# A change to a kernel

A Trainium2 kernel in raw Bass. Each change is traced through the code before it is run; then its result is given, and at the end why.

## The inputs

The reference program's inputs, by name, type and shape:

~~~text
x: float32 [3327, 256]
adj: float32 [3327, 3327]
L0_gnn_W: float32 [256, 256]
L0_gnn_b: float32 [256]
L0_ffn_gate_w: float32 [256, 8]
L0_ffn_gate_b: float32 [8]
L0_ffn_w1: float32 [8, 256, 1024]
L0_ffn_b1: float32 [8, 1024]
L0_ffn_w2: float32 [8, 1024, 256]
L0_ffn_b2: float32 [8, 256]
L1_gnn_W: float32 [256, 256]
L1_gnn_b: float32 [256]
L1_ffn_ln1_g: float32 [256]
L1_ffn_ln1_b: float32 [256]
L1_ffn_ln2_g: float32 [256]
L1_ffn_ln2_b: float32 [256]
L1_ffn_wq: float32 [256, 256]
L1_ffn_bq: float32 [256]
L1_ffn_wk: float32 [256, 256]
L1_ffn_bk: float32 [256]
L1_ffn_wv: float32 [256, 256]
L1_ffn_bv: float32 [256]
L1_ffn_wo: float32 [256, 256]
L1_ffn_bo: float32 [256]
L1_ffn_router_w: float32 [256, 8]
L1_ffn_router_b: float32 [8]
L1_ffn_w1: float32 [8, 256, 1024]
L1_ffn_b1: float32 [8, 1024]
L1_ffn_w2: float32 [8, 1024, 256]
L1_ffn_b2: float32 [8, 256]
~~~

## The kernel

This version passes the check below. Parts that the changes do not touch are left out, as marked.

~~~python
import numpy as np
from contextlib import ExitStack
import concourse.bass as bass
from concourse import mybir
F32 = mybir.dt.float32
F32R = mybir.dt.float32r
BF16 = mybir.dt.bfloat16
I32 = mybir.dt.int32
ALU = mybir.AluOpType
ACT = mybir.ActivationFunctionType
AX = mybir.AxisListType
ds = bass.ds
TOKENS, D, HID, EXPERTS, HEADS = 3327, 256, 1024, 8, 8
P = 128
DK = D // HEADS
NT = -(-TOKENS // P)
NP = NT * P
# ... lines 18 to 23 left out
TOP_K = 2
# ... lines 25 to 78 left out
def normalise(nc, m, s, src, dst):
    stats, rooted, applied = s("stats"), s("var_rooted"), s("applied")
    DVE_SHARE = NT * 3 // 5
    with nc.sbuf_tensor(named("bn_st"), [P, NT, 6], F32) as st, nc.sbuf_tensor(named("bn_mv"), [P, NT, 2], F32) as mv, \
# ... lines 83 to 86 left out
        def _(dve):
            c = Count(stats)
            for k in range(NT):
                c.inc(dve.bn_stats(st[:, k, :], src[:, k, :]))
# ... lines 91 to 97 left out
            for k in range(DVE_SHARE):
                dve.tensor_scalar(dst[:, k, :], src[:, k, :], mv[:, k, 0:1], rs[:, k:k + 1], ALU.subtract, ALU.mult)
            dve.drain()
        @block.scalar
        def _(act):
# ... lines 103 to 105 left out
            for k in range(DVE_SHARE, NT):
                act.activation(dst[:, k, :], src[:, k, :], ACT.Identity, bias=nb[:, k:k + 1], scale=rs[:, k:k + 1])
            act.drain()
def transposed_products(nc, m, s, src, products, take_act, take_dve, n_psum):
    turned, copied, multiplied = s("turned"), s("copied"), s("multiplied")
    act_took, dve_took = s("act_took"), s("dve_took")
    with nc.sbuf_tensor(named("xt"), [P, 2, KT, P], F32) as xt, nc.psum_tensor(named("ps_turn"), [P, 2, 512], F32) as ps_turn, \
            nc.psum_tensor(named("ps_prod"), [P, 2, n_psum, 512], F32) as ps, nc.Block() as block:
        @block.tensor
        def _(pe):
            def turn(k):
                if k >= 2:
                    pe.wait_ge(copied, k - 1)
                for j in range(KT):
                    last = pe.transpose(ps_turn[:, k % 2, j * P:(j + 1) * P], src[:, k, j * P:(j + 1) * P], m.ident[:])
# ... lines 121 to 144 left out
                take_act(act, k, ps[:, k % 2], act_took)
            act.wait_ge(act_took, NT)
        @block.vector
        def _(dve):
            for k in range(NT):
                dve.wait_ge(multiplied, k + 1)
                take_dve(dve, k, ps[:, k % 2], act_took, dve_took)
            dve.wait_ge(dve_took, NT)
RCHUNK = 512
PIECE = 2
PIECES = NT // PIECE
PIECE_RING = 4
RAW_RING = {True: 5, False: 4}
TOGETHER = 4
X_GROUPS = [(0, 2), (2, 10), (10, 18), (18, NT)]
GOT = 4
WIDTHS = [min(RCHUNK, NP - c * RCHUNK) for c in range(-(-NP // RCHUNK))]
CHUNKS = len(WIDTHS)
PAST_END = 30
def first_tile(c):
    return min(NT, c * RCHUNK // P)
def chunk_tiles(c):
    return range(first_tile(c), first_tile(c + 1))
def piece_order():
    jobs = [(c, pc) for pc in range(PIECES) for c in range(TOGETHER)]
    jobs += [(c, pc) for c in range(TOGETHER, CHUNKS) for pc in range(PIECES)]
    ends = [jobs.index((c, PIECES - 1)) for c in range(CHUNKS)]
    turns = [ends[TOGETHER - 1] + 6 * c for c in range(CHUNKS - 1)] + ends[-1:]
    banks = [c if c < TOGETHER else c - TOGETHER & 1 for c in range(CHUNKS)]
    return jobs, ends, turns, banks
def at_positions(pairs):
    table = {}
    for position, what in pairs:
        table.setdefault(position, []).append(what)
    return lambda g: table.get(g, ())
def graph_layer(nc, m, t, s, first):
    jobs, ends, turns, banks = piece_order()
    w, dis, bias = (m.wg0, m.dis0, m.rows[:, 0, :]) if first else (m.wg1, m.dis1, m.rows[:, 1, :])
    raw_ring = RAW_RING[first]
    pairs = [(turns[c], c, k // 2, q) for c in range(CHUNKS) for q, k in enumerate(chunk_tiles(c)[::2])]
    evacuations = at_positions([(ends[c] + 4, c) for c in range(CHUNKS)])
# ... lines 186 to 205 stand in the diff
    hi_made, lo_made, used = s("hi_made"), s("lo_made"), s("pieces_used")
    evacuated, multiplied, taken, chain = s("sums_evacuated"), s("rows_multiplied"), s("rows_taken"), s("rows_added")
    x_stats, seen, seen_rooted, offset_made = s("x_stats"), s("x_seen"), s("x_rooted"), s("x_offset")
    moments, rooted, normed = s("tile_moments"), s("tile_rooted"), s("tiles_normed")
    turned, copied, produced, read = s("tiles_turned"), s("turned_copied"), s("tail_produced"), s("tail_read")
    if first:
        made, params_loaded, x_loaded = s("made"), s("params_loaded"), [s(f"x_loaded{n}") for n in range(len(X_GROUPS))]
        rows_loaded, summed, reduced = [s("rows_loaded0"), s("rows_loaded1")], s("rows_summed"), s("rows_reduced")
        clamped, clamp_rooted = s("degree_clamped"), s("clamped_rooted")
        zero_made, cleared = s("zero_made"), s("slots_cleared")
        m.pool_dma.append(cleared)
    else:
# ... lines 218 to 225 stand in the diff
        y_hi, y_lo = sb("y_hi", [P, NT, D], F32R), sb("y_lo", [P, NT, D], F32R)
        factor, offset = sb("y_factor", [P, NT]), sb("y_offset", [P, NT])
        raw = sb("adj_raw", [P, raw_ring, PIECE * RCHUNK])
        hi, lo = sb("adj_hi", [P, PIECE_RING, PIECE * RCHUNK], F32R), sb("adj_lo", [P, PIECE_RING, PIECE * RCHUNK], F32R)
        sums, tmp = sb("gnn_sums", [P, TOGETHER, KT, RCHUNK]), sb("gnn_tmp", [P, 2, D])
        y = sums[:, 1].rearrange("p j n -> p (j n)").rearrange("p (k d) -> p k d", d=D)
        xt = sb("xt", [P, 2, KT, P])
        if first:
            adj_rows = m.xhat[:].rearrange("p t d -> p (t d)").rearrange("p (r n) -> p r n", r=2)
            zeros, iota_i, deg_tmp = sb("zeros", [P, ZERO_COLS]), sb("iota_i", [P, 64], I32), sb("deg_tmp", [P, 2, NT])
        else:
            got = m.xhat
            wqk, wv = sb("wqk", [P, 2, KT, D]), m.wg0
            qk_hi, qk_lo = sb("qk_hi", [P, 2, G, P], F32R), sb("qk_lo", [P, 2, G, P], F32R)
        acc = ctx.enter_context(nc.psum_tensor(named("ps_acc"), [P, 4, KT, RCHUNK], F32))
        ps_w, ps_turn, ps_qk, ps_v = acc[:, 3, 0], acc[:, 2, 0], acc[:, 3, 1], acc[:, 2, 1]
        block = ctx.enter_context(nc.Block())
        @block.gpsimd
        def _(pool):
            if first:
                make_constants(pool, m, iota_i, made)
                pool.memset(zeros[:], 0.0).then_inc(zero_made, 1)
                pool.wait_ge(zero_made, 1)
                pool.wait_ge(used, PIECES * TOGETHER)
                done = 0
                for slots, chunks in ((m.slots0, MOE0_CHUNKS), (m.slots1, MOE1_CHUNKS)):
                    cols = chunks * CHUNK // P * D
                    view = slots[0:chunks * CHUNK, :].rearrange("(p n) d -> p (n d)", p=P)
                    for n in range(0, cols, ZERO_COLS):
                        width = min(ZERO_COLS, cols - n)
                        pool.dma_start(view[:, n:n + width], zeros[:, 0:width]).then_inc(cleared, 16)
# ... lines 257 to 266 stand in the diff
                pool.tensor_tensor(m.x[:, at, :], m.x[:, at, :], m.rows[:, 5:6, :].broadcast_to([P, at.stop - at.start, D]),
                                   ALU.add).then_inc(biased, 1)
            def store(k):
                pool.wait_ge(split, k + 1)
                for n, part in enumerate((qk_hi, qk_lo)):
                    pool.dma_start(m.qk[n, :, :, k * P:(k + 1) * P].rearrange("g p n -> p g n"), part[:, k % 2].bitcast(F32))\
                        .then_inc(qk_kept[k % 2], 16)
            for n in range(TOP_K * NT):
                if n >= GOT:
                    pool.wait_ge(added, n - GOT + 1)
# ... lines 277 to 287 stand in the diff
                pool.wait_ge(qk_kept[k], 16 * NT)
            pool.wait_ge(biased, CHUNKS)
        @block.sync
        def _(sp):
            def load_rows(i):
                if i >= 2:
                    sp.wait_ge(reduced if i % 2 else summed, i // 2)
                sp.dma_start(adj_rows[:, i % 2, :], t["adj"][i * P:(i + 1) * P, :]).then_inc(rows_loaded[i % 2], 16)
            if first:
                load_rows(0)
                load_rows(1)
            else:
# ... lines 300 to 313 stand in the diff
                act.wait_ge(rows_loaded[0], pc * 16 + 16)
                act.activation(adj_rows[:, 0, :], adj_rows[:, 0, :], ACT.Copy, accum_out=m.deg[:, 2 * pc:2 * pc + 1]).then_inc(summed, 1)
            def root_rows(pc):
                at = slice(2 * pc, 2 * pc + 2)
                act.wait_ge(seen, pc + 1)
                act.activation(m.roots[:, 0:1 + first, at], m.guarded[:, 0:1 + first, at], ACT.Sqrt).then_inc(seen_rooted, 1)
            def scale_rows(pc):
                act.wait_ge(offset_made, pc + 1)
                for k in (2 * pc, 2 * pc + 1):
                    if k >= 2 * PIECE:
                        act.wait_ge(y_lo_made, k - 2 * PIECE + 1)
                    act.activation(y[:, k % (2 * PIECE), :], m.x[:, k, :], ACT.Identity, bias=offset[:, k:k + 1],
                                   scale=factor[:, k:k + 1]).then_inc(t_made, 1)
                for k in (2 * pc, 2 * pc + 1):
                    act.wait_ge(t_made, k + 1)
                    act.activation(y_hi[:, k, :], y[:, k % (2 * PIECE), :], ACT.Copy).then_inc(y_hi_made, 1)
            def round_piece(g):
                n = PIECE * WIDTHS[jobs[g][0]]
                act.wait_ge(loaded[g % raw_ring], g // raw_ring * 16 + 16)
                if g >= PIECE_RING:
                    act.wait_ge(used, g - PIECE_RING + 1)
                act.activation(hi[:, g % PIECE_RING, 0:n], raw[:, g % raw_ring, 0:n], ACT.Copy).then_inc(hi_made, 1)
            def evacuate(c):
                n = WIDTHS[c]
                act.wait_ge(used, ends[c] + 1)
                if c >= TOGETHER:
                    act.wait_ge(multiplied, first_tile(c - TOGETHER + 1) // 2)
# ... lines 341 to 348 stand in the diff
                for k in (2 * p, 2 * p + 1):
                    act.activation(dst[:, k, :], src[:, k, :], ACT.Identity, bias=m.shift[:, k:k + 1], scale=m.roots[:, 0, k:k + 1]).then_inc(done, 1)
            def copy_turned(p):
                act.wait_ge(turned, p + 1)
                if p:
                    act.wait_ge(produced, p if first else 2 * p)
                if first:
                    act.activation(xt[:].rearrange("p a j n -> p (a j n)"), ps_turn, ACT.Copy).then_inc(copied, 1)
                    return
                both = ps_turn.rearrange("p (a j n) -> p a j n", a=2, j=KT)
                for j in range(KT):
                    last = act.activation(xt[:, :, j, :], both[:, :, j, :], ACT.Identity, bias=m.cols[:, 2 + j:3 + j], scale=m.cols[:, j:j + 1])
                last.then_inc(copied, 1)
            def take_logits(p):
                act.wait_ge(produced, p + 1)
                act.activation(m.logits[:, 2 * p:2 * p + 2, :].rearrange("p t e -> p (t e)"), ps_v[:, 0:2 * EXPERTS], ACT.Copy).then_inc(read, 1)
            def round_product(k):
                act.wait_ge(lifted, k + 1)
                if k >= 2:
                    act.wait_ge(qk_kept[k % 2], k // 2 * 32)
                act.activation(qk_hi[:, k % 2].rearrange("p g n -> p (g n)"),
                               qk_lo[:, k % 2].bitcast(F32).rearrange("p g n -> p (g n)"), ACT.Copy).then_inc(read, 1)
            def load_x(n):
                a, b = X_GROUPS[n]
                act.dma_start(m.x[:, a:b, :], t["x"][:, a:b, :]).then_inc(x_loaded[n], 16)
            if first:
                load_x(0)
                load_x(1)
                sum_rows(0)
            root_rows(0)
            scale_rows(0)
            if first:
                for dst, src in ((m.wg0, t["W0"]), (m.wg1, t["W1"]), (m.gate, t["gate"]), (m.router, t["router"]),
                                 (m.rows, t["rows"]), (m.cols, t["cols"]), (m.bias8, t["bias8"])):
                    act.dma_start(dst[:], src).then_inc(params_loaded, 16)
                load_x(2)
                load_x(3)
            for g in range(len(jobs) + PAST_END):
                if g < len(jobs):
                    c, pc = jobs[g]
                    if first and c == 0 and pc + 1 < PIECES:
                        sum_rows(pc + 1)
                    round_piece(g)
                    if c == 1 and pc + 1 < PIECES:
                        root_rows(pc + 1)
                    if c == 3 and pc + 1 < PIECES:
                        scale_rows(pc + 1)
# ... lines 396 to 401 stand in the diff
                    root(c, 0)
# ... lines 403 to 427 stand in the diff
                        last = pe.matmul(ps_w[:, i * D:(i + 1) * D], sums[:, c % TOGETHER, j, at], w[:, j, :], start=j == 0, stop=j == KT - 1)
                last.then_inc(multiplied, 1)
            def turn(p):
                if first:
                    pe.wait_ge(normed, 2 * p + 2)
                    if p == 0:
                        pe.wait_ge(made, MADE)
                else:
                    pe.wait_ge(normed2, 2 * p + 2)
                if p:
                    pe.wait_ge(copied, p)
                for i in range(2):
                    for j in range(KT):
                        last = pe.transpose(ps_turn[:, i * D + j * P:i * D + (j + 1) * P], m.xhat[:, 2 * p + i, j * P:(j + 1) * P], m.ident[:])
                last.then_inc(turned, 1)
            def produce_logits(p):
                pe.wait_ge(copied, p + 1)
                if p:
                    pe.wait_ge(read, p)
                for i in range(2):
                    for j in range(KT):
                        last = pe.matmul(ps_v[:, i * EXPERTS:(i + 1) * EXPERTS], xt[:, i, j, :], m.gate[:, j, :], start=j == 0, stop=j == KT - 1)
                last.then_inc(produced, 1)
            def produce(k):
                pe.wait_ge(copied, k // 2 + 1)
                if k == 0:
                    pe.wait_ge(wide_loaded, 48)
                if k:
                    pe.wait_ge(lifted, k)
                for g in range(G):
                    for j in range(KT):
                        pe.matmul(ps_qk[:, g * P:(g + 1) * P], wqk[:, g // HG, j, g % HG * P:(g % HG + 1) * P], xt[:, k % 2, j, :],
                                  start=j == 0, stop=j == KT - 1)
# ... lines 461 to 468 stand in the diff
                    n = PIECE * WIDTHS[c]
                    if c < TOGETHER:
                        pe.wait_ge(y_lo_made, PIECE * (pc + 1))
                    elif pc == 0:
                        pe.wait_ge(evacuated, c - TOGETHER + 1 if c < TOGETHER + 2 else c - 1)
                    pe.wait_ge(hi_made, g + 1)
                    pe.wait_ge(lo_made, g + 1)
                    for a in range(PIECE):
                        k = PIECE * pc + a
                        at = slice(a * WIDTHS[c], (a + 1) * WIDTHS[c])
                        for j in range(KT):
                            cols = slice(j * P, (j + 1) * P)
                            out = acc[:, banks[c], j, 0:WIDTHS[c]]
                            pe.matmul(out, y_hi[:, k, cols], hi[:, g % PIECE_RING, at], start=k == 0, stop=False)
                            pe.matmul(out, y_hi[:, k, cols], lo[:, g % PIECE_RING, at], start=False, stop=False)
                            last = pe.matmul(out, y_lo[:, k, cols], hi[:, g % PIECE_RING, at], start=False, stop=k == NT - 1)
                    last.then_inc(used, 1)
                for c, q, p in w_products(g):
                    times_w(c, q, p)
                for n in produced_at(g):
                    produce_logits(n) if first else produce(n)
                for p in turned_at(g):
                    turn(p)
        @block.vector
        def _(dve):
            counts = Count(x_stats)
            def combine(pc):
                for n in range(4 * pc, 4 * pc + 4):
                    k, which = n // TOP_K, n % TOP_K
                    dve.wait_ge(come[n % GOT], 16 * (n // GOT) + 16)
                    if which:
                        dve.wait_ge(added, n)
                    dve.scalar_tensor_tensor(m.x[:, k, :], got[:, n % GOT, :], m.weights[which][:, k:k + 1], m.x[:, k, :],
                                             ALU.mult, ALU.add).then_inc(added, 1)
                dve.wait_ge(added, 4 * pc + 4)
            def see_rows(pc):
                at = slice(2 * pc, 2 * pc + 2)
                if first:
                    for n, (a, _) in enumerate(X_GROUPS):
                        if a == 2 * pc:
                            dve.wait_ge(x_loaded[n], 16)
# ... lines 510 to 513 left out
                if first:
# ... lines 515 to 519 left out
                if first:
# ... lines 521 to 525 left out
            def invert_rows(pc):
                at = slice(2 * pc, 2 * pc + 2)
                both = slice(0, 1 + first)
# ... lines 529 to 532 left out
            def split_row_tile(k):
                dve.wait_ge(y_hi_made, k + 1)
                dve.tensor_tensor(y_lo[:, k, :], y[:, k % (2 * PIECE), :], y_hi[:, k, :].bitcast(F32),
                                  ALU.subtract).then_inc(y_lo_made, 1)
            def split_piece(g):
                n = PIECE * WIDTHS[jobs[g][0]]
# ... lines 539 to 541 left out
                dve.tensor_tensor(lo[:, g % PIECE_RING, 0:n], raw[:, g % raw_ring, 0:n],
                                  hi[:, g % PIECE_RING, 0:n].bitcast(F32), ALU.subtract).then_inc(lo_made, 1)
            def take(c, p):
                dve.wait_ge(multiplied, p + 1)
                if p:
                    dve.wait_ge(chain, 2 * p)
                for i, k in enumerate((2 * p, 2 * p + 1)):
                    dve.scalar_tensor_tensor(tmp[:, i, :], ps_w[:, i * D:(i + 1) * D], dis[:, k:k + 1], bias, ALU.mult, ALU.add).then_inc(taken, 1)
                for i, k in enumerate((2 * p, 2 * p + 1)):
                    dve.wait_ge(taken, k + 1)
                    if first:
                        dve.tensor_tensor(m.x[:, k, :], tmp[:, i, :], m.x[:, k, :], ALU.add).then_inc(chain, 1)
                    else:
                        dve.scalar_tensor_tensor(m.x[:, k, :], tmp[:, i, :], 0.0, m.x[:, k, :], ALU.max, ALU.add).then_inc(chain, 1)
                for k in (2 * p, 2 * p + 1):
                    dve.wait_ge(chain, k + 1)
                    counts.inc(dve.bn_stats(m.st[:, k, :], m.x[:, k, :]))
            def begin_root(c):
                at = slice(first_tile(c), first_tile(c + 1))
# ... lines 561 to 564 left out
                dve.tensor_scalar(m.guarded[:, 0, at], m.mv[:, at, 1], LN_EPS, None, ALU.add).then_inc(moments, 1)
            def end_root(c, n):
                at = slice(first_tile(c), first_tile(c + 1))
                inverse_root(dve, counts, rooted, n, m.roots[:, 0, at], m.guarded[:, 0, at], m.shift[:, at])
                dve.scalar_tensor_tensor(m.shift[:, at], m.mv[:, at, 0], -1.0, m.roots[:, 0, at], ALU.mult, ALU.mult).then_inc(scaled, 1)
            def lift_product(k):
                dve.wait_ge(produced, k + 1)
                dve.tensor_tensor(m.xhat[:, k, :], ps_v[:, 0:D], m.rows[:, 4, :], ALU.add)
                if k >= 2:
                    dve.wait_ge(qk_kept[k % 2], k // 2 * 32)
                dve.tensor_tensor(qk_lo[:, k % 2].bitcast(F32), ps_qk.rearrange("p (g n) -> p g n", n=P),
                                  m.cols[:, 4:4 + G].rearrange("p (g a) -> p g a", a=1).broadcast_to([P, G, P]), ALU.add).then_inc(lifted, 1)
            def split_product(k):
                dve.wait_ge(read, k + 1)
                dve.tensor_tensor(qk_lo[:, k % 2], qk_lo[:, k % 2].bitcast(F32), qk_hi[:, k % 2].bitcast(F32), ALU.subtract).then_inc(split, 1)
            see_rows(0)
            invert_rows(0)
            for k in range(PIECE):
                split_row_tile(k)
            for g in range(len(jobs) + PAST_END):
                if g < len(jobs):
                    c, pc = jobs[g]
                    split_piece(g)
                    if pc + 1 < PIECES:
                        if c == 0:
                            see_rows(pc + 1)
                        elif c == 2:
                            invert_rows(pc + 1)
                        elif c == 3:
                            for k in (2 * pc + 2, 2 * pc + 3):
                                split_row_tile(k)
                    if first and g == ends[3]:
                        dve.tensor_scalar(deg_tmp[:, 0, :], m.deg[:], 1e-34, None, ALU.max).then_inc(clamped, 1)
                        inverse_root(dve, counts, clamp_rooted, 1, m.dis1[:], deg_tmp[:, 0, :], deg_tmp[:, 1, :])
                        counts.inc(dve.tensor_scalar(deg_tmp[:, 1, :], m.deg[:], 0.0, None, ALU.is_gt))
                        counts.settle(dve)
                        counts.inc(dve.tensor_tensor(m.dis1[:], m.dis1[:], deg_tmp[:, 1, :], ALU.mult))
                for c, p in takes(g):
                    take(c, p)
                if not first:
                    for k in split_at(g):
                        split_product(k)
                    for k in taken_at(g):
                        lift_product(k)
# ... lines 609 to 615 stand in the diff
                        for k in chunk_tiles(c):
# ... lines 617 to 623 stand in the diff
    c_act, c_dve, c_pe = s("route_exp"), s("route_dve"), s("route_sums")
    with ExitStack() as ctx:
        def sb(name, shape, dt=F32):
            return ctx.enter_context(nc.sbuf_tensor(named("rt_" + name), shape, dt))
        hots = [sb(f"choice{k}", [P, NT, EXPERTS]) for k in range(top)]
        prob, key, mask = sb("prob", [P, NT, EXPERTS]), sb("key", [P, NT, EXPERTS]), sb("mask", [P, NT, EXPERTS])
        rank, best, total = sb("rank", [P, NT, EXPERTS]), sb("best", [P, NT]), sb("total", [P, NT])
        carry = sb("carry", [P, NT + 1, EXPERTS])
        steps, full = sb("steps", [P, EXPERTS, NCH]), sb("full", [P, EXPERTS])
        ends, base = sb("ends", [P, EXPERTS + 1]), sb("base", [P, EXPERTS])
        fine = sb("fine", [P, NT])
        mask_at = []
        owner, owner_f = sb("owner", [P, chunks, EXPERTS]), sb("owner_f", [P, chunks])
        ps = ctx.enter_context(nc.psum_tensor(named("ps_rank"), [P, 2, 512], F32))
        block = ctx.enter_context(nc.Block())
        W = NT * EXPERTS
        rounds = 1 if capacity is None else 2
        def over_experts(a):
            return a.rearrange("p (t a) -> p t a", a=1).broadcast_to([P, NT, EXPERTS])
        def by_expert(a):
            return a.rearrange("p (a e) -> p a e", a=1).broadcast_to([P, NT, EXPERTS])
        @block.vector
        def _(dve):
            c = Count(c_dve)
            def do(ins):
                c.inc(ins)
                c.settle(dve)
            up = m.iota[:, 1:EXPERTS + 1]
            do(dve.tensor_tensor(mask[:], m.logits[:], by_expert(bias), ALU.add))
            do(dve.tensor_reduce(best[:], mask[:], AX.X, ALU.max))
            do(dve.tensor_tensor(key[:], mask[:], over_experts(best[:]), ALU.subtract))
            dve.wait_ge(c_act, 1)
            do(dve.tensor_reduce(total[:], prob[:], AX.X, ALU.add))
            do(dve.reciprocal(total[:], total[:]))
            do(dve.tensor_tensor(prob[:], prob[:], over_experts(total[:]), ALU.mult))
            def first_of(values, hot):
                do(dve.tensor_reduce(best[:], values[:], AX.X, ALU.max))
                do(dve.tensor_tensor(key[:], values[:], over_experts(best[:]), ALU.is_equal))
                do(dve.tensor_tensor(key[:], key[:], by_expert(m.falling[:]), ALU.mult))
                do(dve.tensor_reduce(total[:], key[:], AX.X, ALU.max))
                do(dve.tensor_tensor(hot[:], key[:], over_experts(total[:]), ALU.is_equal))
            do(dve.tensor_scalar(m.falling[:], m.iota[:, 0:EXPERTS], -1.0, float(EXPERTS), ALU.mult, ALU.add))
# ... lines 666 to 707 left out
            for n, (hot, (put, get)) in enumerate(zip(rows_of, slot_sets)):
# ... lines 709 to 740 left out
def expert_layers(nc, m, t, s, layer, chunks, slots, results):
    loaded = [s("expert_loaded0"), s("expert_loaded1")]
# ... lines 743 to 752 left out
    with ExitStack() as ctx:
# ... lines 754 to 772 left out
        def _(sp):
            with sp.Fori(0, chunks // 2) as i:
                for k in range(2):
                    n = i * 2 + k
                    sp.wait_ge(weights_lo, n * 2 + 2)
                    e = sp.value_load(m.owner[0:1, ds(n, 1)], min_val=0, max_val=EXPERTS - 1)
                    sp.dma_start(rows[:, k], slots[ds(i * 2 * CHUNK + k * CHUNK, CHUNK), :].rearrange("(a p) d -> p a d", p=P)).then_inc(loaded[k], 16)
                    for dst, src in ((w[:, k, 0, :], w1_d), (w[:, k, 1, :], w2_d)):
                        sp.dma_start(dst, src[ds(e, 1)].rearrange("a p n -> (a p) n")).then_inc(loaded[k], 16)
                    sp.wait_ge(out_made, n + 1)
                    for dst, src in ((b1[:, k, :], b1_d), (b2[:, k, :], b2_d)):
                        sp.dma_start(dst, src[ds(e, 1)].rearrange("a p n -> (a p) n")).then_inc(bias_loaded[k], 16)
        def arrived(eng, n, k):
            eng.wait_ge(loaded[k], n * 24 + (48 - 24 * k))
        @block.tensor
        def _(pe):
# ... lines 789 to 799 left out
            def one(n, k, has_next):
                pe.wait_ge(rows_lo, n + 1)
                pe.wait_ge(weights_lo, n * 2 + 5)
                for h in range(HT):
                    pe.wait_ge(gelu_made, n * HT + (h + 1))
                    for j in range(KT):
                        at = slice(j * HID + h * P, j * HID + (h + 1) * P)
# ... lines 807 to 813 left out
                for h in range(HT):
                    if h % 2 == 0:
                        pe.wait_ge(hidden_lo, n * PAIRS + (PAIRS + h // 2 + 1))
                    for a in range(TT):
                        at, rows_at = slice(h * D, (h + 1) * D), slice(a * P, (a + 1) * P)
# ... lines 819 to 843 left out
        def _(dve):
# ... lines 845 to 856 left out
            def one(n, k, has_next):
                dve.wait_ge(out_ps, n + 1)
                for q in range(PAIRS):
                    two = slice(2 * q, 2 * q + 2)
# ... lines 861 to 884 left out
def mixture_gather(nc, m, s, results, gets, weights, x):
    RING = 4
    come = [s(f"row_come{k}") for k in range(RING)]
    added = s("row_added")
    with nc.sbuf_tensor(named("got"), [P, RING, D], F32) as got, nc.Block() as block:
        jobs = [(k, c) for k in range(NT) for c in range(len(gets))]
        @block.gpsimd
        def _(pool):
            for n, (k, c) in enumerate(jobs):
                if n >= RING:
                    pool.wait_ge(added, n - RING + 1)
                pool.indirect_dma_start(out=got[:, n % RING, :], out_offset=None, in_=results,
                                        in_offset=bass.IndirectOffsetOnAxis(gets[c][:, k:k + 1], 0)).then_inc(come[n % RING], 16)
        @block.vector
        def _(dve):
            for n, (k, c) in enumerate(jobs):
                dve.wait_ge(come[n % RING], 16 * (n // RING) + 16)
# ... lines 902 to 905 left out
            dve.wait_ge(added, len(jobs))
def gate_logits(nc, m, s, src, w):
# ... lines 908 to 915 left out
    transposed_products(nc, m, s, src, products, take_act, take_dve, 1)
def mixture(nc, m, t, s, layer, src, bias, capacity, chunks, slots, results, x, idle_pool=None):
    n_rows = TOP_K if capacity is None else 1
    with ExitStack() as ctx:
        puts = [ctx.enter_context(nc.sbuf_tensor(f"mx{layer}_put{c}", [P, NT], I32)) for c in range(n_rows)]
        mixture_routes(nc, m, s, bias, TOP_K, capacity, chunks, list(zip(puts, m.gets)), m.weights, idle_pool)
        mixture_scatter(nc, m, s, src, slots, puts)
# ... lines 923 to 929 left out
RING = 6
# ... lines 931 to 936 left out
def attention_jobs():
    jobs = {}
# ... lines 939 to 941 left out
    for cycle in range(-MAX_AHEAD, BLOCKS * CYCLES + OUT_AT + 1):
# ... lines 943 to 949 left out
        jobs[cycle] = [(count + n,) + job for n, job in enumerate(now)]
        count += len(now)
    return jobs
# ... lines 953 to 964 left out
def attend(nc, m, t, s):
    jobs = attention_jobs()
    flat = [job for cycle in sorted(jobs) for job in jobs[cycle]]
# ... lines 968 to 982 left out
    with ExitStack() as ctx:
# ... lines 984 to 997 left out
        def _(sp):
            def load_stack(hg, piece):
                cols = slice(K_PIECES[piece][0] * P, K_PIECES[piece][1] * P)
                for r, part in enumerate((0, 0, 1)):
                    sp.dma_start(kst[r * DK:(r + 1) * DK, :, cols].bitcast(F32),
                                 m.qk[part, HG + hg, :, cols].rearrange("(h p) n -> p h n", p=DK)).then_inc(k_loaded[piece], 16)
            def load_queries(g):
                hg, b = divmod(g, NCH)
                if g >= 2:
                    sp.wait_ge(x_made, last_max[g - 2] + 1)
                sp.dma_start(queries[:, g % 2, :].bitcast(F32), m.qk[0, hg, :, b * CHUNK:(b + 1) * CHUNK]).then_inc(queries_loaded[g % 2], 16)
            def load_query_stack(g):
                hg, b = divmod(g, NCH)
                if g >= 2:
                    sp.wait_ge(scored, tile_unit[(g - 1) * NT - 1] + 2)
                for r, part in enumerate((0, 1, 0)):
                    sp.dma_start(qst[r * DK:(r + 1) * DK, g % 2, :, :].bitcast(F32),
                                 m.qk[part, hg, :, b * CHUNK:(b + 1) * CHUNK].rearrange("(h p) n -> p h n", p=DK)).then_inc(q_loaded[g % 2], 16)
            load_queries(0)
            for kc in range(KC):
                cols = slice(kc * KEYS, min(NP, (kc + 1) * KEYS))
                sp.dma_start(keys[:, 0, cols].bitcast(F32), m.qk[0, HG, :, cols]).then_inc(first_keys[kc], 16)
            sp.wait_ge(first_keys[KC - 1], 16)
# ... lines 1021 to 1025 left out
            sp.dma_start(wo[:], t["wo"]).then_inc(wo_loaded, 16)
            sp.dma_start(keys[:, 1, :].bitcast(F32), m.qk[0, HG + 1]).then_inc(keys_loaded, 16)
            load_queries(2)
            for g in range(2, BLOCKS):
# ... lines 1030 to 1032 left out
                if g == NCH:
                    for piece, (_, end) in enumerate(K_PIECES):
                        if piece == 2:
                            load_queries(g + 2)
                        sp.wait_ge(scored, tile_unit[(NCH - 1) * NT + end - 1] + 2)
                        load_stack(1, piece)
        @block.gpsimd
        def _(pool):
# ... lines 1041 to 1046 left out
            for g in range(BLOCKS):
                for n, k in enumerate(POOL_TILES[1:], 1):
# ... lines 1049 to 1062 left out
        def _(pe):
            def scores(g, k, halves):
                hg = g // NCH
                for n, (start, _) in enumerate(K_PIECES):
# ... lines 1067 to 1081 left out
            def values(g, k):
# ... lines 1083 to 1087 left out
                for h in range(FOUR):
                    last = pe.matmul(ps_oz[h * DK:(h + 1) * DK, 0, :], m.xhat[0:rows, k, (hg * FOUR + h) * DK:(hg * FOUR + h + 1) * DK],
# ... lines 1090 to 1096 left out
            def run(job):
# ... lines 1098 to 1103 left out
                if kind == "max":
# ... lines 1105 to 1108 left out
                    for hh in range(2):
                        at = slice((2 * hp + hh) * DK, (2 * hp + hh + 1) * DK)
                        last = pe.matmul(ps_x[:, pair + hh, :], queries[at, g % 2, qt * P:(qt + 1) * P],
                                         keys[at, g // NCH, kc * KEYS:(kc + 1) * KEYS], start=True, stop=True)
                elif kind == "tail":
                    for q in range(QT):
                        for hh in range(2):
                            at = slice((2 * hp + hh) * DK, (2 * hp + hh + 1) * DK)
# ... lines 1117 to 1137 left out
            for cycle in sorted(jobs):
# ... lines 1139 to 1147 left out
                for job in jobs[cycle]:
# ... lines 1149 to 1156 left out
                elif g >= 1:
# ... lines 1158 to 1160 left out
                for job in jobs[cycle]:
# ... lines 1162 to 1166 left out
        def _(act):
# ... lines 1168 to 1179 left out
            for cycle in sorted(jobs):
# ... lines 1181 to 1196 left out
        def _(dve):
            def take(job):
                u, kind, g, qt, hp, kc = job
                pair, heads = slice(u % 2 * 2, u % 2 * 2 + 2), slice(2 * hp, 2 * hp + 2)
# ... lines 1201 to 1205 left out
                elif kind == "tail":
# ... lines 1207 to 1214 left out
            for cycle in sorted(jobs):
                g, c = divmod(cycle, CYCLES)
                for job in jobs[cycle]:
                    take(job)
                if g >= 1 and DIVIDE_AT <= c < DIVIDE_AT + DIVIDE_PARTS:
                    at = slice((c - DIVIDE_AT) * CHUNK // DIVIDE_PARTS, (c - DIVIDE_AT + 1) * CHUNK // DIVIDE_PARTS)
# ... lines 1221 to 1225 left out
def second_mixture(nc, m, t, s):
    normalise(nc, m, s, m.x, m.xhat)
    scaled, loaded, added = s("ln2_scaled"), s("x_back"), s("back_added")
    with nc.sbuf_tensor(named("x_back"), [P, NT, D], F32) as back, nc.Block() as block:
        @block.sync
        def _(sp):
            sp.dma_start(back[:].rearrange("p t d -> p (t d)"), m.x_kept).then_inc(loaded, 16)
        @block.gpsimd
        def _(pool):
            pool.wait_ge(loaded, 16)
# ... lines 1236 to 1238 left out
        def _(dve):
            dve.tensor_tensor(m.xhat[:], m.xhat[:], m.rows[:, 2:3, :].broadcast_to([P, NT, D]), ALU.mult).then_inc(scaled, 1)
            dve.wait_ge(scaled, 1)
            dve.tensor_tensor(m.xhat[:], m.xhat[:], m.rows[:, 3:4, :].broadcast_to([P, NT, D]), ALU.add).then_inc(scaled, 1)
            dve.wait_ge(scaled, 2)
    gate_logits(nc, m, s, m.xhat, m.router)
    mixture(nc, m, t, s, 1, m.xhat, m.bias8[:, 1, :], CAPACITY, MOE1_CHUNKS, m.slots1, m.results1, m.x)
class Memory:
    def __init__(self, nc, ctx):
# ... lines 1248 to 1251 left out
        self.pool_dma = []
        self.x, self.xhat = sb("x", [P, NT, D]), sb("xhat", [P, NT, D])
        self.ident, self.ident_b = sb("ident", [P, P]), sb("ident_b", [P, P], BF16)
        self.ones, self.before = sb("ones", [P, P]), sb("before", [P, P])
# ... lines 1256 to 1271 left out
        self.x_kept, self.qk = dram("x_kept", [P, NT * D]), dram("qk_parts", [2, 2 * HG, P, NP])
def program(nc, t, out, phases="gnn0 moe0 gnn1 att moe1"):
    NAMES.clear()
    with ExitStack() as ctx:
        used = [0]
        def stage():
            taken = []
            def sem(name):
                used[0] += 1
                taken.append(nc.alloc_semaphore(f"{name}_{used[0]}"))
# ... lines 1282 to 1284 left out
        first, s = stage()
        graph_layer(nc, m, t, s, True)
        if "moe0" in phases:
            _, s = stage()
            mixture(nc, m, t, s, 0, m.xhat, m.bias8[:, 0, :], None, MOE0_CHUNKS, m.slots0, m.results0, None,
                    idle_pool=lambda: nc.clear_and_free_semaphores([x for x in first if x not in m.pool_dma]))
# ... lines 1291 to 1299 left out
        _, s = stage()
        put = s("out_stored")
        with nc.Block() as block:
            @block.sync
            def _(sp):
                sp.dma_start(out, m.x[:]).then_inc(put, 16)
                sp.wait_ge(put, 16)
def host_layout(inputs):
# ... lines 1308 to 1312 left out
    by_row = adj.T.reshape(PIECES, PIECE, P, NP)
    whole = NP // RCHUNK * RCHUNK
    head = by_row[..., :whole].reshape(PIECES, PIECE, P, whole // RCHUNK, RCHUNK).transpose(3, 0, 2, 1, 4)
    tail = by_row[..., whole:].transpose(0, 2, 1, 3)
    a = {"x": x.reshape(NT, P, D).transpose(1, 0, 2), "adj": adj,
         "adjT": head.reshape(-1, P, PIECE * RCHUNK), "adjT_tail": tail.reshape(PIECES, P, -1)}
# ... lines 1319 to 1345 left out
~~~

## The check

Each version is built for the chip and then run in the instruction-level simulator with its race detector on. The run must end, and the outputs must be finite and agree with the reference within bounds. A version can fail by a data race, a semaphore race, a deadlock, NaN or inf, wrong values, a read of memory that it has not written, or a refusal by the build. The simulator fills memory that was never written with NaN and refuses most reads of bytes that still belong to an earlier tile.

## Change 1, to the kernel above

~~~diff
--- before.py
+++ after.py
@@ -186,20 +186,23 @@
     w_products = at_positions([(at + 1 + 2 * q, (c, q, p)) for at, c, p, q in pairs])
     takes = at_positions([(at + 6 + 2 * q, (c, p)) for at, c, p, q in pairs])
     roots_begin, roots_end = at_positions([(turns[c] + 8, c) for c in range(CHUNKS)]), at_positions([(turns[c] + 9, c) for c in range(CHUNKS)])
-    applies = at_positions([(at + 10 + q, p) for at, c, p, q in pairs])
-    roots2_begin, roots2_end = at_positions([(turns[c] + 12, c) for c in range(CHUNKS)]), at_positions([(turns[c] + 13, c) for c in range(CHUNKS)])
-    applies2 = at_positions([(at + 14 + q, p) for at, c, p, q in pairs])
+    applies = at_positions([(at + (10 if first else 13) + q, p) for at, c, p, q in pairs])
+    keeps = at_positions([(turns[c] + 11, c) for c in range(CHUNKS)])
+    roots2_begin, roots2_end = at_positions([(turns[c] + 15, c) for c in range(CHUNKS)]), at_positions([(turns[c] + 16, c) for c in range(CHUNKS)])
+    applies2 = at_positions([(at + 17 + q, p) for at, c, p, q in pairs])
+    norms = sorted((turns[c] + (15 if second else 8), second, c) for c in range(CHUNKS) for second in range(1 if first else 2))
+    norm = {(c, second): n for n, (_, second, c) in enumerate(norms)}
     if first:
         turned_at = at_positions([(at + 8 + 2 * q, p) for at, c, p, q in pairs])
         copied_at = at_positions([(at + 13 + 2 * q, p) for at, c, p, q in pairs])
         produced_at = at_positions([(at + 10 + 2 * q, p) for at, c, p, q in pairs])
         taken_at = at_positions([(at + 15 + 2 * q, p) for at, c, p, q in pairs])
     else:
-        turned_at = at_positions([(at + 12 + 3 * q, p) for at, c, p, q in pairs])
-        copied_at = at_positions([(at + 16 + 3 * q, p) for at, c, p, q in pairs])
-        produced_at = at_positions([(at + 13 + 3 * q + i, 2 * p + i) for at, c, p, q in pairs for i in range(2)])
-        taken_at = at_positions([(at + 17 + 3 * q + i, 2 * p + i) for at, c, p, q in pairs for i in range(2)])
-        split_at = at_positions([(at + 18 + 3 * q + i, 2 * p + i) for at, c, p, q in pairs for i in range(2)])
+        turned_at = at_positions([(at + 15 + 3 * q, p) for at, c, p, q in pairs])
+        copied_at = at_positions([(at + 19 + 3 * q, p) for at, c, p, q in pairs])
+        produced_at = at_positions([(at + 16 + 3 * q + i, 2 * p + i) for at, c, p, q in pairs for i in range(2)])
+        taken_at = at_positions([(at + 20 + 3 * q + i, 2 * p + i) for at, c, p, q in pairs for i in range(2)])
+        split_at = at_positions([(at + 21 + 3 * q + i, 2 * p + i) for at, c, p, q in pairs for i in range(2)])
     G = 2 * HG
     scaled, t_made, y_hi_made, y_lo_made = s("rows_scaled"), s("t_made"), s("y_hi_made"), s("y_lo_made")
     loaded = [s(f"adj_loaded{k}") for k in range(raw_ring)]
@@ -218,8 +221,8 @@
         wide_loaded, normed2, biased = s("qkv_loaded"), s("tiles_normed2"), s("bias_added")
         come, added = [s(f"row_come{n}") for n in range(GOT)], s("row_added")
         lifted = s("qk_lifted")
-        x_kept, qk_kept, split = s("x_kept"), [s("qk_kept0"), s("qk_kept1")], s("qk_split")
-        m.pool_dma.extend([x_kept] + qk_kept + come)
+        x_kept, qk_kept, split = [s("x_kept0"), s("x_kept1")], [s("qk_kept0"), s("qk_kept1")], s("qk_split")
+        m.pool_dma.extend(qk_kept + come)
     with ExitStack() as ctx:
         def sb(name, shape, dt=F32):
             return ctx.enter_context(nc.sbuf_tensor(named(name), shape, dt))
@@ -257,10 +260,6 @@
                         done += 16
                 pool.wait_ge(cleared, done)
                 return
-            def keep(c):
-                at = slice(first_tile(c), first_tile(c + 1))
-                pool.wait_ge(chain, first_tile(c + 1))
-                pool.dma_start(m.x_kept[:, at.start * D:at.stop * D], m.x[:, at, :].rearrange("p t d -> p (t d)")).then_inc(x_kept, 16)
             def add_output_bias(c):
                 at = slice(first_tile(c), first_tile(c + 1))
                 pool.wait_ge(normed2, first_tile(c + 1))
@@ -277,11 +276,8 @@
                 pool.indirect_dma_start(out=got[:, n % GOT, :], out_offset=None, in_=m.results0,
                                         in_offset=bass.IndirectOffsetOnAxis(m.gets[n % TOP_K][:, n // TOP_K:n // TOP_K + 1], 0))\
                     .then_inc(come[n % GOT], 16)
-            keep(0)
             for c in range(CHUNKS):
                 add_output_bias(c)
-                if c + 1 < CHUNKS:
-                    keep(c + 1)
                 for k in chunk_tiles(c):
                     store(k)
             for k in range(2):
@@ -300,14 +296,23 @@
                 for n, name in enumerate(("wq", "wk")):
                     sp.dma_start(wqk[:, n], t[name]).then_inc(wide_loaded, 16)
                 sp.dma_start(wv[:], t["wv"]).then_inc(wide_loaded, 16)
-            for g, (c, pc) in enumerate(jobs):
-                if first and c in (0, 2) and 2 * pc + 2 + c // 2 < NT:
-                    load_rows(2 * pc + 2 + c // 2)
-                if g >= raw_ring:
-                    sp.wait_ge(lo_made, g - raw_ring + 1)
-                n = PIECE * WIDTHS[c]
-                src = t["adjT"][c * PIECES + pc] if WIDTHS[c] == RCHUNK else t["adjT_tail"][pc]
-                sp.dma_start(raw[:, g % raw_ring, 0:n], src).then_inc(loaded[g % raw_ring], 16)
+            def keep(c):
+                at = slice(first_tile(c), first_tile(c + 1))
+                sp.wait_ge(chain, at.stop)
+                sp.dma_start(m.x_kept[:, at.start * D:at.stop * D], m.x[:, at, :].rearrange("p t d -> p (t d)")).then_inc(x_kept[c % 2], 16)
+            for g in range(len(jobs) + PAST_END):
+                if g < len(jobs):
+                    c, pc = jobs[g]
+                    if first and c in (0, 2) and 2 * pc + 2 + c // 2 < NT:
+                        load_rows(2 * pc + 2 + c // 2)
+                    if g >= raw_ring:
+                        sp.wait_ge(lo_made, g - raw_ring + 1)
+                    n = PIECE * WIDTHS[c]
+                    src = t["adjT"][c * PIECES + pc] if WIDTHS[c] == RCHUNK else t["adjT_tail"][pc]
+                    sp.dma_start(raw[:, g % raw_ring, 0:n], src).then_inc(loaded[g % raw_ring], 16)
+                if not first:
+                    for c in keeps(g):
+                        keep(c)
         @block.scalar
         def _(act):
             def sum_rows(pc):
@@ -341,8 +346,7 @@
                 act.activation(sums[:, c % TOGETHER, :, 0:n], acc[:, banks[c], :, 0:n], ACT.Copy).then_inc(evacuated, 1)
             def root(c, which):
                 at = slice(first_tile(c), first_tile(c + 1))
-                n = which + (c if first else 2 * c)
-                act.wait_ge(moments, n + 1)
+                act.wait_ge(moments, norm[c, which] + 1)
                 act.activation(m.roots[:, 0, at], m.guarded[:, 0, at], ACT.Sqrt).then_inc(rooted, 1)
             def apply(p, src, dst, done, n):
                 act.wait_ge(scaled, n)
@@ -396,6 +400,10 @@
                 if first and g == ends[3]:
                     act.wait_ge(clamped, 1)
                     act.activation(m.dis1[:], deg_tmp[:, 0, :], ACT.Sqrt).then_inc(clamp_rooted, 1)
+                for n in taken_at(g):
+                    take_logits(n) if first else round_product(n)
+                for p in copied_at(g):
+                    copy_turned(p)
                 for c in evacuations(g):
                     evacuate(c)
                 for c in roots_end(g):
@@ -403,25 +411,23 @@
                 for p in applies(g):
                     c = 2 * p * P // RCHUNK
                     if first:
-                        apply(p, m.x, m.xhat, normed, c + 1)
+                        apply(p, m.x, m.xhat, normed, norm[c, 0] + 1)
                     else:
-                        act.wait_ge(x_kept, 16 * c + 16)
-                        apply(p, m.x, m.x, normed, 2 * c + 1)
+                        act.wait_ge(x_kept[c % 2], c // 2 * 16 + 16)
+                        apply(p, m.x, m.x, normed, norm[c, 0] + 1)
                 if not first:
                     for c in roots2_end(g):
                         root(c, 1)
                     for p in applies2(g):
-                        apply(p, m.x, m.xhat, normed2, 2 * (2 * p * P // RCHUNK) + 2)
-                for n in taken_at(g):
-                    take_logits(n) if first else round_product(n)
-                for p in copied_at(g):
-                    copy_turned(p)
+                        apply(p, m.x, m.xhat, normed2, norm[2 * p * P // RCHUNK, 1] + 1)
         @block.tensor
         def _(pe):
             def times_w(c, q, p):
                 pe.wait_ge(evacuated, max(c + 1, TOGETHER))
                 if p:
                     pe.wait_ge(taken, 2 * p)
+                elif first:
+                    pe.wait_ge(params_loaded, 16 * 7)
                 for i in range(2):
                     at = slice((2 * q + i) * P, (2 * q + i + 1) * P)
                     for j in range(KT):
@@ -461,8 +467,6 @@
                 for j in range(KT):
                     last = pe.matmul(ps_v[:, 0:D], xt[:, k % 2, j, :], wv[:, j, :], start=j == 0, stop=j == KT - 1)
                 last.then_inc(produced, 1)
-            if first:
-                pe.wait_ge(params_loaded, 16 * 7)
             for g in range(len(jobs) + PAST_END):
                 if g < len(jobs):
                     c, pc = jobs[g]
@@ -609,7 +613,7 @@
                 for c in roots_begin(g):
                     begin_root(c)
                 for c in roots_end(g):
-                    end_root(c, c + 1 if first else 2 * c + 1)
+                    end_root(c, norm[c, 0] + 1)
                 if not first:
                     for c in roots2_begin(g):
                         dve.wait_ge(normed, first_tile(c + 1))
@@ -617,7 +621,7 @@
                             counts.inc(dve.bn_stats(m.st[:, k, :], m.x[:, k, :]))
                         begin_root(c)
                     for c in roots2_end(g):
-                        end_root(c, 2 * c + 2)
+                        end_root(c, norm[c, 1] + 1)
             counts.settle(dve)
             dve.wait_ge(chain, NT)
 def mixture_routes(nc, m, s, bias, top, capacity, chunks, slot_sets, weights, idle_pool=None):
~~~

### Trace

1. The hunks in order.
   - Positions: second-layer `applies` moves to +13, `keeps` appears at +11, second roots move to +15/+16, `applies2` to +17, and the transposes, products, lifts and splits each move by 3. New `norms`/`norm` number the `moments` and `scaled` increments.
   - Semaphores: `x_kept` becomes two and leaves `m.pool_dma`.
   - Pool: `keep` and its calls go.
   - SP: the loop runs to `len(jobs) + PAST_END` and issues `keep(c)`.
   - ACT: `root` waits by `norm`; `taken_at` and `copied_at` move ahead of evacuations; the `apply` waits change.
   - PE: the `params_loaded` wait moves into `times_w`.
   - DVE: `end_root` counts come from `norm`.

2. Numbers. NT=26, NP=3328, CHUNKS=7 (the last holds tiles 24 and 25), PIECES=13, 52+39=91 jobs. `ends` = 48,49,50,51,64,77,90. `turns` = 51,57,63,69,75,81,90. The loops run g=0..120. The last split is 90+21+1=112 and the last `copied_at` is 109, so nothing falls off the end.

3. Do the `norm` numbers match issue order? The first norms begin at 59,65,71,77,83,89,98 and the second at 66,72,78,84,90,96,105. Sorted: c0, c1, c0', c2, c1', c3, c2', c4, c3', c5, c4', c5', c6, c6'. On DVE at g=66 `roots_end` finishes c1 and then `roots2_begin` opens c0'; at 67 c0' ends. So begins and ends both follow the sorted order. The old `2 * c + 1` would be wrong here, since c1 now precedes c0'. ACT roots run at 60, 66 (c1), 67 (c0'), the same order, waiting `moments` 1, 2, 3. In the first layer `norm[c,0]` = c, as before. Counts agree.

4. Can `keep` read `m.x` too early, or can its bytes be overwritten while it reads? `sp.wait_ge(chain, at.stop)` for c=0 is 4, for c=6 is 26; `chain` rises once per tile in DVE order. The next writer is `apply(p, m.x, m.x, normed, ...)`, behind `x_kept[c % 2]` at `c // 2 * 16 + 16`: c=0 16 on semaphore 0, c=1 16 on semaphore 1, c=5 48, c=6 64. Each value equals all DMAs issued on that semaphore so far. Pool's bias add writes `m.x` after `normed2`, which follows `normed` and so the keep. The old Pool `chain` wait is covered by that chain.

5. Can two keeps on one semaphore mix? The Trainium skill's DMA page warns that two in-flight DMAs sharing a semaphore can fill each other's count. keep(2) needs chain 12, made by DVE at g=71. DVE passed `dve.wait_ge(normed, 4)` at 66, and ACT raised that only after seeing x_kept[0] at 16. keep(4): chain 20 at DVE g=83, after normed for c2 at 78. keep(6): chain 26 at 96, after c4 at 90. On semaphore 1: c3 at 77 after c1 at 72; c5 at 89 after c3 at 84. The previous keep is always complete and seen before the next is issued. The mixing is excluded.

6. Can SP stall the stream? keep(0) sits after the load of g=62 and waits for DVE g=59, which needs pieces only up to 59, already issued. Keep(5) at 92 and keep(6) at 101 follow the last load at 90. ACT g=64 waits for keep(0), but load 64 follows it in SP order needing `lo_made` 61, which is DVE g=60. No cycle.

7. ACT reordering, first layer: can `take_logits` or `copy_turned` now block an evacuation that PE needs? Evacuations fall at 52..55, 68, 81, 94. At 68 `take_logits(1)` needs produced 2, PE g=63. At 94 `copy_turned(10)` needs turned 11 (PE 89) and produced 10 (PE 87), while PE at 91 is blocked on evacuated 7. Both are earlier on PE, so ACT proceeds to `evacuate(6)`. At 81 neither table has an entry.

8. ACT reordering, second layer. At 81 `round_product(7)` needs lifted 8: DVE lifts it at 81 after produced 8, made by PE 77; PE reaches evacuated 6 only at 82. At 94 `copy_turned(8)` needs turned 9 (PE 90) and produced 16 (PE 89); PE blocks at 91. At 93 `round_product(15)` needs lifted 16 and produced 16, also PE 89. On DVE, lifts precede `roots_end` within a g, so ACT waiting `lifted` before `root` does not close a loop with `rooted`.

9. PE waiting ahead of itself: produce(0) at 67 needs copied 1, ACT 70; `round_piece(70)` needs used 67, and PE at 67 has issued 68. produce(1) at 68 needs lifted 1, DVE 71; ACT 71 needs used 68, PE has 69. turn(0) at 66 needs normed2 2, ACT 68, which needs scaled 3, DVE 67, and used 65, available. produce(7) at 77 needs lifted 7 at DVE 80; ACT 80 needs used 77, PE has 78. turn(8) at 90 needs ACT 92, whose `round_product(14)` needs produced 15, PE 88. w_products at 70 needs taken 12, DVE 71, with multiplied 6 from PE 66. No cycle.

10. Pool stores: round_product(7) waits qk_kept[1] at 96, stores 1, 3 and 5. Store(5) follows `add_output_bias(1)`, normed2 8, ACT 75. Round_product(14) needs store(12), behind normed2 16, ACT 87. Both earlier.

11. Moved `params_loaded`: the parameters are first used by PE as `w` in `times_w(0,0,0)`, p=0, which takes the 112 wait; `m.gate` comes later on PE. DVE reads `m.rows` in `take` after `multiplied` 1, hence after that wait. The accumulation matmuls read only `y_hi`, `y_lo`, `hi`, `lo`. Nothing printed reads a parameter before the wait.

12. Reused small buffers: the second `begin_root` rewrites `m.guarded` after `rooted` was waited in the first `end_root`, as the passed count shows; `m.shift` is rewritten after `normed` for the chunk, so ACT's first apply has read it. `m.xhat` as `got` is consumed by g about 48, before `applies2` at 68.

13. The x_kept semaphores are SP DMA semaphores like `loaded`, and every increment has been waited on by ACT. One extra semaphore is a small growth.

14. Weighing: no fault has been met. The riskiest new access is the SP DMA reading `m.x` before ACT normalises it in place; `act.wait_ge(x_kept[c % 2], c // 2 * 16 + 16)` with the DVE `normed` wait closes it. The forecast is that the version passes.

Verdict before the run: it passes the check (chance of passing: 85 in 100).

### Result

The version passed the check. It also gave the right result on a Trainium2 chip.

## Why change 1 passed

A near version failed with a semaphore race:

~~~text
SemaphoreRace: SP (I-5425) increments semaphore 158:x_kept_99 from 96 to 112 and is not ordered after Activation (I-6027)'s wait for it >= 96, which can be met by SP (I-5423) (incremented it to 96) and also by this update: on hardware the wait may pass after either.
~~~

From that version to this one:

~~~diff
--- before.py
+++ after.py
@@ -222,5 +222,5 @@
         come, added = [s(f"row_come{n}") for n in range(GOT)], s("row_added")
         lifted = s("qk_lifted")
-        x_kept, qk_kept, split = s("x_kept"), [s("qk_kept0"), s("qk_kept1")], s("qk_split")
+        x_kept, qk_kept, split = [s("x_kept0"), s("x_kept1")], [s("qk_kept0"), s("qk_kept1")], s("qk_split")
         m.pool_dma.extend(qk_kept + come)
     with ExitStack() as ctx:
@@ -300,5 +300,5 @@
                 at = slice(first_tile(c), first_tile(c + 1))
                 sp.wait_ge(chain, at.stop)
-                sp.dma_start(m.x_kept[:, at.start * D:at.stop * D], m.x[:, at, :].rearrange("p t d -> p (t d)")).then_inc(x_kept, 16)
+                sp.dma_start(m.x_kept[:, at.start * D:at.stop * D], m.x[:, at, :].rearrange("p t d -> p (t d)")).then_inc(x_kept[c % 2], 16)
             for g in range(len(jobs) + PAST_END):
                 if g < len(jobs):
@@ -414,5 +414,5 @@
                         apply(p, m.x, m.xhat, normed, norm[c, 0] + 1)
                     else:
-                        act.wait_ge(x_kept, 16 * c + 16)
+                        act.wait_ge(x_kept[c % 2], c // 2 * 16 + 16)
                         apply(p, m.x, m.x, normed, norm[c, 0] + 1)
                 if not first:
~~~

The delicate point is ACT's wait for a keep while the next keep may already be in flight. The message shows keep(6), raising one semaphore from 96 to 112, unordered with ACT's `>= 96`, which is chunk 5's wait (16·5+16).

The code agrees. Chunk 5's first apply stands at ACT g=94. keep(6) needs `chain` 26, which DVE makes in `takes` at g=96, before the `normed` wait for chunk 5 in that same g. PE's product for that take (g=91) needs `evacuate(6)`, which ACT issues at g=94 ahead of the applies. Up to g=90 the piece stream likely orders earlier pairs, since DVE's split of a piece follows ACT's rounding of it (the split's wait lines are left out). Past 90 no pieces remain.

With `x_kept[c % 2]`, keep(6) takes semaphore 0 from 48 to 64. The wait it could disturb is chunk 4's `>= 48` at ACT g=88, and DVE passes `normed` 20 at g=90, before the take at 96. The other same-parity pairs close likewise.

The rule, from the message and the DMA page: a wait must not be satisfiable by a later increment that is ordered neither after the wait nor after the increments it counts; two in-flight DMAs sharing a semaphore can fill each other's count. The near version on a chip: not run.

The trace in hindsight. Step 5 decided it: it follows each same-parity pair through `chain` and `normed`, and its values (71/66, 83/78, 96/90, 77/72, 89/84) recount correctly.

Step 12 is off in one place: "consumed by g about 48". The last printed `see_rows(pc + 1)` call, pc=11 with c=0, is at g=44, so the margin before g=68 is larger. That `combine` runs there rests on left-out lines. Step 12's `rooted` claim also rests on unprinted `inverse_root`.

Step 14 names the in-place read as riskiest, whereas the near version broke on the count that step 5 closed. The pass settles steps 12 and 13 for the check; the chip result was right too.

To carry over. When DMA stores that an engine waits for one by one share a semaphore, check for each wait that the next increment is ordered after it or after the increments it counts, especially past the end of the loop's main stream. If it is not, see whether alternating semaphores leave an ordered chain to the increment two steps on.
